# Transformer layer: ALiBi causal attention and top-2 mixture-of-experts feed-forward

A Trainium2 kernel in raw Bass, and a series of changes to it. Each change is traced through the code, then its result is given.

Tokens are normalised and projected to queries, keys and values, and queries and keys are cut into bf16 parts that travel through DRAM into the row stacks `qs` and `ks`. A loop over 16 groups of four heads runs 12 units per group: TensorE makes transposed scores in PSUM banks 0 to 3, ScalarE exponentiates them, GpSimd zeroes future keys on diagonals, and TensorE adds the products with the values in banks 6 and 7. One group ahead, `chunk` matmuls take turns in banks 4 and 5 so that VectorE can find each query's maximum, which `split_maxima` turns into stack rows. After the output projection, 72 slot tiles of 128 routed rows pass through gate, up and down matmuls, are scattered back by token, and are combined into `out`. Engines are ordered by counting semaphores; `s_chunk` and `s_read` count the turns of banks 4 and 5.

## The inputs

The reference program's inputs, by name, type and shape:

~~~text
L0_attn_x: float32 [4, 1024, 128]
L0_attn_Wq: float32 [128, 128]
L0_attn_bq: float32 [128]
L0_attn_Wk: float32 [128, 128]
L0_attn_bk: float32 [128]
L0_attn_Wv: float32 [128, 128]
L0_attn_bv: float32 [128]
L0_attn_Wo: float32 [128, 128]
L0_attn_bo: float32 [128]
L0_ffn_Wr: float32 [128, 8]
L0_ffn_Wg: float32 [8, 128, 512]
L0_ffn_Wu: float32 [8, 128, 512]
L0_ffn_Wd: float32 [8, 512, 128]
~~~

## The kernel

This version passes the check below. Parts that the changes do not touch are left out, as marked.

~~~python
import numpy as np
import concourse.bass as bass
from concourse import mybir
from contextlib import ExitStack
fp32 = mybir.dt.float32
bf16 = mybir.dt.bfloat16
i32 = mybir.dt.int32
u32 = mybir.dt.uint32
u16 = mybir.dt.uint16
ALU = mybir.AluOpType
ACT = mybir.ActivationFunctionType
AX = mybir.AxisListType
P = 128
B, T, C = 4, 1024, 128
H, HD = 16, 8
N = B * T
NT = N // P
BT = T // P
HG = 4
NHG = H // HG
G = B * NHG
HALF = T // 2
QT = HALF // P
PARTS = 3
SPLIT = PARTS * PARTS * HD
ROW_ONE = SPLIT
ROW_ZERO = ROW_ONE + PARTS
ROW_MAX = 99
ROWS = ROW_MAX + PARTS
STEP = 5
STEPS = (P - 1) // STEP
ROWS_DIAG = ROWS + STEPS
E, TOPK, HID = 8, 2, 512
HC = HID // P
SLOT_TILES = N * TOPK // P + E
ROW = C + 2
PAD = 8
NEG = -3.0e38
EPS = 1e-5
DEPTH_SCALE = 1.0 / np.sqrt(12)
UNITS = 12
SEQ0 = UNITS * HG + 1
SEQ = UNITS * HG + 2
class Count:
    def __init__(self, c, i=None, a=0):
        self.c, self.i, self.a = c, i, a
    def __add__(self, k):
        return Count(self.c + k, self.i, self.a)
    def __mul__(self, k):
        return Count(self.c * k, self.i, self.a * k)
    def __floordiv__(self, k):
        assert self.a % k == 0
        return Count(self.c // k, self.i, self.a // k)
    def __mod__(self, k):
        assert self.a % k == 0
        return self.c % k
    def v(self):
        return self.c if self.i is None else self.i * self.a + self.c
def max_unit(u):
    if u < 4:
        return u, 0, P * (u + 1), True
    if u < 8:
        return u, 0, HALF, False
    return u - 4, 1, P * (u - 7), True
def prob_unit(u):
    if u < 4:
        return 0, u, P * u, True
    if u < 8:
        return 1, u - 4, 0, False
    return 1, u - 4, P * (u - 8), True
def truncated_parts(a):
    parts, rest = [], a.astype(np.float32)
    for _ in range(PARTS):
        bits = rest.view(np.uint32) & np.uint32(0xFFFF0000)
        parts.append((bits >> 16).astype(np.uint16))
        rest = rest - bits.view(np.float32)
    return parts
def constants(nc):
    start = 2.0 ** (-2.0 ** -(np.log2(H) - 3))
    slopes = np.array([start * start ** i for i in range(H)], np.float32)
    bias = -slopes[:, None] * (T - 1 - np.arange(T, dtype=np.float32))[None, :]
    parts = np.stack(truncated_parts(bias), 1)
    parts = parts.reshape(NHG, HG, PARTS, T).transpose(0, 2, 1, 3)
    alibi = np.tile(parts, (B, 1, 1, 1))
    i = np.arange(P)
    causal = np.zeros((P, HALF), np.float32)
    causal[:, HALF - P:] = np.where(i[None, :] <= i[:, None], 0.0, NEG)
    edge = STEP * (1 + np.arange(STEPS))[:, None]
    fixed_q, fixed_k = np.zeros((2, ROWS_DIAG - ROW_ONE, P), np.uint16)
    one, huge = 0x3F80, 0xF149
    fixed_q[:PARTS] = one
    fixed_q[ROWS - ROW_ONE:] = np.where(i[None, :] < edge, one, 0)
    fixed_k[ROW_MAX - ROW_ONE:ROWS - ROW_ONE] = one
    fixed_k[ROWS - ROW_ONE:] = np.where(i[None, :] >= edge, huge, 0)
    before = np.where(i[:, None] < i[None, :], 0x3F80, 0).astype(np.uint16)
    return (nc.inline_tensor(np.ascontiguousarray(alibi), name="alibi_parts"),
            nc.inline_tensor(np.eye(P, dtype=np.float32), name="identity"),
            nc.inline_tensor(causal, name="causal_bias"),
            nc.inline_tensor(before, name="before_in_tile"),
            nc.inline_tensor(fixed_q, name="fixed_q"), nc.inline_tensor(fixed_k, name="fixed_k"))
def build(nc, x, Wq, bq, Wk, bk, Wv, bv, Wo, bo, Wr, Wg, Wu, Wd, out):
    alibi, eye, causal, before, fixed_q, fixed_k = [t.ap() for t in constants(nc)]
    q_split = nc.dram_tensor("q_split", [G, HG, (2 * PARTS - 1) * HD, T], bf16).ap()
    k_split = nc.dram_tensor("k_split", [G, HG, PARTS * HD, T], bf16).ap()
    slots = nc.dram_tensor("slots", [SLOT_TILES * P, ROW], fp32).ap()
    routed = nc.dram_tensor("routed", [N * TOPK + PAD * P, C], fp32).ap()
    ctx = ExitStack()
    with ctx:
        def sb(name, shape, dt=fp32):
            return ctx.enter_context(nc.sbuf_tensor(name, shape, dt))
        def sem(name):
            return ctx.enter_context(nc.semaphore(name))
        def sems(name, n=2):
            return [sem(f"{name}{i}") for i in range(n)]
        ps = ctx.enter_context(nc.psum_tensor("ps", [P, 8, HALF], fp32))
# ... lines 116 to 171 left out
        hid = [sb(f"hid{i}", [P, HID]) for i in range(2)]
        hid_t = [sb(f"hid_t{i}", [P, HID]) for i in range(2)]
        y_out = [sb(f"y_out{i}", [P, C]) for i in range(2)]
        y_idx = [sb(f"y_idx{i}", [P, 1], u32) for i in range(4)]
        heads = ot
        at_sb = hid
        xres = gate
        xbo = hid_t
        yres = [prob_sb[:, i * 2 * HALF:(i + 1) * 2 * HALF] for i in range(2)]
        fin = [prob_sb[:, (4 + i) * HALF:(5 + i) * HALF] for i in range(2)]
        s_const, s_bias, s_fixed, s_ones, s_pad, s_padded, s_iota = [sem("s_" + n) for n in (
            "const", "bias", "fixed", "ones", "pad", "padded", "iota")]
        s_x, s_rest, s_part2, s_part3, s_split = [sems("s_" + n) for n in ("x", "rest", "part2", "part3", "split")]
        s_xc, s_sq, s_var, s_std, s_ln, s_xn, s_xt_ps, s_xt, s_qk_ps, s_qk, s_v_ps, s_v, s_lg_ps, s_lg = [
            sem("s_" + n) for n in ("xc", "sq", "var", "std", "ln", "xn", "xt_ps", "xt", "qk_ps", "qk", "v_ps", "v",
                                    "lg_ps", "lg")]
        s_rt, s_gap, s_gap_exp, s_mask, s_count, s_meta, s_owner, s_weights = [sem("s_" + n) for n in (
            "rt", "gap", "gap_exp", "mask", "count", "meta", "owner", "weights")]
        s_load = [sems(f"s_load{i}_") for i in range(2)]
        s_chunk = sem("s_chunk")
        s_read = sem("s_read")
# ... lines 193 to 218 left out
        CONST = 12 * 16
        GROUP_LOAD = 7 * 16
        def wait_apart(eng, waited, count):
            eng.wait_ge(waited, count.v())
            if count.i is not None:
                eng.nop(nofuse=True)
        def loop_of_groups(eng, step, last):
            with eng.Fori(0, last // 2) as i:
                for k in range(2):
                    step(Count(1 + k, i, 2))
        def loop_of_slots(eng, step):
            for s in range(4):
                step(Count(s))
            with eng.Fori(0, SLOT_TILES // 4 - 2) as i:
                for k in range(4):
                    step(Count(4 + k, i, 4))
            for s in range(SLOT_TILES - 4, SLOT_TILES):
                step(Count(s))
        def turn0(g):
            return g * SEQ + SEQ0
        def chunk_turn(u, h):
            return HG * u + h + (u >= 2) + (u >= 5)
        MT1_TURN, MT0_TURN = 2 * HG, 5 * HG + 1
        @block.sync
        def _(sp):
            for b in range(2):
                sp.dma_start(xb[b].rearrange("p (j c) -> p j c", c=C),
                             x[b].rearrange("(j p) c -> p j c", p=P)).then_inc(s_x[b], 16)
            for dst, src in ((ident[:, :], eye), (wq_sb[:, :], Wq), (wk_sb[:, :], Wk), (wv_sb[:, :], Wv),
                             (wo_sb[:, :], Wo), (wr_sb[:, :], Wr), (before_sb[:, :].bitcast(u16), before),
                             (causal_sb[:, :], causal),
                             (bias_qk[:, 0:1], bq.rearrange("(c a) -> c a", a=1)),
                             (bias_qk[:, 1:2], bk.rearrange("(c a) -> c a", a=1)),
                             (bv_row[:, :], bv.rearrange("(a c) -> a c", a=1).to_broadcast([P, C])),
                             (bo_row[:, :], bo.rearrange("(a c) -> a c", a=1).to_broadcast([P, C]))):
                sp.dma_start(dst, src).then_inc(s_const, 16)
            def next_tokens(b):
                sp.wait_ge(s_xc, b - 1)
                sp.dma_start(xb[b % 2].rearrange("p (j c) -> p j c", c=C),
                             x[b].rearrange("(j p) c -> p j c", p=P)).then_inc(s_x[b % 2], 16)
            sp.wait_ge(s_pad, 2)
            for i in range(SLOT_TILES // PAD):
                sp.dma_start(slots[i * PAD * P:(i + 1) * PAD * P, :].rearrange("(j p) c -> p j c", p=P),
                             padrow[:, :, :]).then_inc(s_padded, 16)
            for stacks, fixed in ((qs, fixed_q), (ks, fixed_k)):
                for par in range(2):
                    sp.dma_start(stacks[par][ROW_ONE:ROWS_DIAG, :, :, :].rearrange("r f h t -> r (f h t)")
                                 .rearrange("r (m t) -> r m t", t=P).bitcast(u16),
                                 fixed.unsqueeze(1).to_broadcast([ROWS_DIAG - ROW_ONE, 2 * HG * QT, P])
                                 ).then_inc(s_fixed, 16)
            for b in range(B):
                if b + 2 < B:
                    next_tokens(b + 2)
                for s, dst in enumerate((q_split, k_split)):
                    sp.wait_ge(s_part3[s], b + 1)
                    mine = dst[b * NHG:(b + 1) * NHG].rearrange("g h r t -> (g h) r t")
                    for k in range(2 * PARTS - 1 if s == 0 else PARTS):
                        sp.dma_start(mine[:, k * HD:(k + 1) * HD, :],
                                     split[b % 2][:, s, k % PARTS, :]).then_inc(s_split[b % 2], 16)
            for i in range(2):
                sp.wait_ge(s_split[i], 8 * 16 * (B // 2))
            def load(g, hf):
                par = g % 2
                gi = g.v()
                lo = hf * HALF
                done = s_load[par][hf]
                for i in range(PARTS):
                    rows = slice(i * PARTS * HD, (i + 1) * PARTS * HD)
                    sp.dma_start(qs[par][rows, hf, :, :],
                                 q_split[bass.ds(gi, 1), :, i * HD:(i + PARTS) * HD, lo:lo + HALF]
                                 .rearrange("g h r t -> r (g h) t")).then_inc(done, 16)
                    sp.dma_start(ks[par][rows, hf, :, :],
                                 k_split[bass.ds(gi, 1), :, :, lo:lo + HALF]
                                 .rearrange("g h r t -> r (g h) t")).then_inc(done, 16)
                sp.dma_start(ks[par][ROW_ONE:ROW_ZERO, hf, :, :].bitcast(u16),
                             alibi[bass.ds(gi, 1), :, :, lo:lo + HALF]
                             .rearrange("g i h t -> i (g h) t")).then_inc(done, 16)
            def place_maxima(g, hf):
                sp.wait_ge(s_mt, (g * 2 + (hf + 1)).v())
                for i in range(PARTS):
                    dst = qs[g % 2][ROW_MAX + i:ROW_MAX + i + 1, hf, :, :].rearrange("p h t -> p (h t)")
                    sp.dma_start(dst.rearrange("p (m t) -> p m t", t=P), mt[hf][:, i, :]).then_inc(s_mrow[hf], 16)
            sp.wait_ge(s_fixed, 4 * 16)
            for g in range(2):
                for hf in range(2):
                    load(Count(g), hf)
            place_maxima(Count(0), 0)
            def step(g, loads=True, maxima=True):
                place_maxima(g, 1)
                if maxima:
                    place_maxima(g + 1, 0)
                if loads:
                    sp.wait_ge(s_score, (g * 24 + 16).v())
                    load(g + 2, 0)
                    sp.wait_ge(s_score, (g * 24 + 24).v())
                    load(g + 2, 1)
            step(Count(0))
            loop_of_groups(sp, step, G - 4)
            sp.wait_ge(s_lg_ps, B)
            for e in range(E):
                sp.dma_start(wg_sb[:, e * HID:(e + 1) * HID], Wg[e]).then_inc(s_weights, 16)
                sp.dma_start(wu_sb[:, e * HID:(e + 1) * HID], Wu[e]).then_inc(s_weights, 16)
                sp.dma_start(wd_sb[:, e * HID:(e + 1) * HID].rearrange("p (j c) -> p j c", c=C),
                             Wd[e].rearrange("(j p) c -> p j c", p=P)).then_inc(s_weights, 16)
            step(Count(G - 3))
            step(Count(G - 2), loads=False)
            step(Count(G - 1), loads=False, maxima=False)
            for n in range(NT // QT):
                if n >= 2:
                    sp.wait_ge(s_xbo, n - 1)
                b, hf = divmod(n, 2)
                sp.dma_start(xres[n % 2][:, :].rearrange("p (j c) -> p j c", c=C),
                             x[b, hf * HALF:(hf + 1) * HALF].rearrange("(j p) c -> p j c", p=P)
                             ).then_inc(s_xres[n % 2], 16)
            sp.wait_ge(s_padded, 16 * (SLOT_TILES // PAD))
            for r in range(TOPK):
                sp.wait_ge(s_scatter[r], 16 * NT)
            def rows(s):
                if s.a or s.c >= 4:
                    sp.wait_ge(s_y, (s + -3).v())
                    sp.wait_ge(s_yidx, (s + -3).v())
                at = s.v() * P if s.a == 0 else s.i * (s.a * P) + s.c * P
                sp.dma_start(row_in[s % 4][:, :], slots[bass.ds(at, P), :]).then_inc(s_row[s % 4], 16)
            for s in range(4):
                rows(Count(s))
# ... lines 344 to 355 left out
        def _(pool):
            nc.gpsimd.memset(padrow[:, :, :], 0.0).then_inc(s_pad, 1)
            pool.wait_ge(s_pad, 1)
            nc.gpsimd.iota(padrow[:, :, C + 1], pattern=[[P, PAD]], base=N * TOPK, channel_multiplier=1,
                           allow_small_or_imprecise_dtypes=True).then_inc(s_pad, 1)
            nc.gpsimd.memset(ones_bf[:, :], 1.0).then_inc(s_ones, 1)
            for i in range(2):
                nc.gpsimd.memset(vs[i][:, :, :, :], 0.0).then_inc(s_ones, 1)
            pool.wait_ge(s_ones, 3)
            for i in range(2):
                nc.gpsimd.memset(vs[i][:, :, :, HD:HD + 1], 1.0).then_inc(s_ones, 1)
            nc.gpsimd.iota(eidx[:, :], pattern=[[0, NT], [1, E]], base=0, channel_multiplier=0,
                           allow_small_or_imprecise_dtypes=True).then_inc(s_iota, 1)
            nc.gpsimd.iota(tile_no[:, :], pattern=[[1, SLOT_TILES]], base=0, channel_multiplier=0,
                           allow_small_or_imprecise_dtypes=True).then_inc(s_iota, 1)
            nc.gpsimd.iota(meta[:, :, :, 1], pattern=[[TOPK * P, NT], [1, TOPK]], base=0, channel_multiplier=TOPK,
                           allow_small_or_imprecise_dtypes=True).then_inc(s_iota, 1)
            for b in range(B):
                parts = split[b % 2][:, 1]
# ... lines 375 to 382 left out
            def copy_values(g):
                gi = g.v()
                at = gi * (BT * HG * HD)
                nc.gpsimd.tensor_copy(vs[g % 2][:, :, :, 0:HD].rearrange("p j c d -> p (j c) d"),
                                      vall[:, bass.ds(at, BT * HG * HD)].rearrange("p (m d) -> p m d", d=HD)
                                      ).then_inc(s_vcopy, 1)
# ... lines 389 to 404 left out
            def step(g, values=True):
                if values:
                    if g.a or g.c:
                        wait_apart(pool, s_pv, g * UNITS)
                    copy_values(g + 1)
                diagonal = 0
                for u in range(UNITS):
                    if prob_unit(u)[3]:
                        diagonal += 1
                        wait_apart(pool, s_exp, g * 24 + (2 * u + 2))
                        first = prob[u % 2][:, :, 0:P]
                        nc.gpsimd.affine_select(out=first, in_=first, compare_op=ALU.is_ge, fill=0.0, base=0,
                                                pattern=[[0, HG], [1, P]], channel_multiplier=-1).then_inc(s_causal, 1)
                    elif u == 4:
                        for k in range(2):
                            for r in range(TOPK):
                                scatter(g, k, r)
# ... lines 422 to 431 left out
            def put(s):
                pool.wait_ge(s_yidx, (s + 1).v())
                wait_apart(pool, s_y, s + 1)
                pool.indirect_dma_start(routed[:, :], bass.IndirectOffsetOnAxis(ap=y_idx[s % 4][:, :], axis=0),
                                        y_out[s % 2][:, :], None).then_inc(s_routed[s % 2], 16)
            loop_of_slots(pool, put)
        @block.scalar
        def _(act):
# ... lines 440 to 442 left out
            def norm(b):
                act.wait_ge(s_xc, b + 1)
                if b:
                    act.wait_ge(s_var, b)
                nc.scalar.activation(sq, xn[:, b * T:(b + 1) * T], ACT.Square).then_inc(s_sq, 1)
                act.wait_ge(s_var, b + 1)
                if b:
                    act.wait_ge(s_xn, b)
                nc.scalar.activation(stat[:, 2, :], stat[:, 1, :], ACT.Sqrt).then_inc(s_std, 1)
# ... lines 452 to 473 left out
            def take_out(g, hf):
                act.wait_ge(s_pv, (g * UNITS + (4 if hf == 0 else UNITS)).v())
                nc.scalar.copy(ot[hf][:, :], ps[:, 6 + hf, :]).then_inc(s_ocopy, 1)
            def step(g):
                for u in range(UNITS):
                    q0 = prob_unit(u)[2]
                    n = HALF - q0
                    if g.a or g.c or u >= 2:
                        act.wait_ge(s_pv, (g * UNITS + (u - 1)).v())
                    for pair in range(2):
                        act.wait_ge(s_score, (g * 24 + (2 * u + pair + 1)).v())
                        nc.scalar.activation(prob[u % 2][:, 2 * pair:2 * pair + 2, 0:n],
                                             ps[:, 2 * pair:2 * pair + 2, 0:n], ACT.Exp).then_inc(s_exp, 1)
                    if u == 0 and (g.a or g.c):
                        take_out(g + -1, 1)
                    if u == 4:
                        take_out(g, 0)
# ... lines 491 to 499 left out
            def copy_row(s):
                act.wait_ge(s_row_ps, (s + 1).v())
                nc.scalar.copy(row_t[s % 2][:, :], ps[:, 4 + s % 2, 0:P]).then_inc(s_row_t, 1)
            def silu(s):
                act.wait_ge(s_gate_ps, (s + 1).v())
                if s.a or s.c >= 2:
                    act.wait_ge(s_hid, (s + -1).v())
                nc.scalar.activation(gate[s % 2][:, :], ps[:, s % 2, :], ACT.Silu).then_inc(s_gate, 1)
            def weigh(s):
                act.wait_ge(s_y_ps, (s + 1).v())
                if s.a or s.c >= 2:
                    act.wait_ge(s_routed[s % 2], (s // 2 * 16).v())
                nc.scalar.activation(y_out[s % 2][:, :], ps[:, 4 + s % 2, P:2 * P], ACT.Copy,
                                     scale=row_in[s % 4][:, C:C + 1]).then_inc(s_y, 1)
            act.wait_ge(s_res, NT // QT)
            copy_row(Count(0))
            silu(Count(0))
            copy_row(Count(1))
            def expert(s):
                peeled = not s.a
                if not peeled or s.c + 1 < SLOT_TILES:
                    silu(s + 1)
                if not peeled or s.c >= 1:
                    weigh(s + -1)
                if not peeled or s.c + 2 < SLOT_TILES:
                    copy_row(s + 2)
            loop_of_slots(act, expert)
            weigh(Count(SLOT_TILES - 1))
            for n in range(NT // QT):
                act.wait_ge(s_fin, n + 1)
                b, hf = divmod(n, 2)
                act.dma_start(out[b, hf * HALF:(hf + 1) * HALF].rearrange("(j p) c -> p j c", p=P),
                              fin[n % 2].rearrange("p (j c) -> p j c", c=C)).then_inc(s_out[n % 2], 16)
            for i in range(2):
                act.wait_ge(s_out[i], 16 * (NT // QT // 2))
        @block.vector
        def _(dve):
            chain = [0]
            def link(ins):
                chain[0] += 1
                ins.then_inc(s_ln, 1)
                dve.wait_ge(s_ln, chain[0])
            inv, var, std, r, t = [stat[:, i, :] for i in range(5)]
            def col(a):
                return a.unsqueeze(2).to_broadcast([P, BT, C])
            def tiles(a):
                return a.rearrange("p (j c) -> p j c", c=C)
            def norm(b):
                dve.wait_ge(s_x[b % 2], 16 * (b // 2 + 1))
                link(nc.vector.tensor_reduce(inv, tiles(xb[b % 2]), AX.X, ALU.add))
                link(nc.vector.tensor_scalar(t, inv, 1.0 / C, None, ALU.mult))
                mine = tiles(xn[:, b * T:(b + 1) * T])
# ... lines 552 to 563 left out
            def split_queries(b):
                parts = split[b % 2][:, 0]
                dve.wait_ge(s_qk, 4 * b + 2)
                nc.vector.tensor_tensor(rest[0], full[0], parts[:, 0, :], ALU.subtract).then_inc(s_rest[0], 1)
                dve.wait_ge(s_rest[0], b + 1)
                nc.vector.tensor_copy(parts[:, 1, :], rest[0]).then_inc(s_part2[0], 1)
                dve.wait_ge(s_part2[0], b + 1)
                nc.vector.tensor_tensor(parts[:, 2, :], rest[0], parts[:, 1, :], ALU.subtract).then_inc(s_part3[0], 1)
            def values(b):
                dve.wait_ge(s_v_ps, b + 1)
                dst = vall[:, b * T:(b + 1) * T].rearrange("p (g j c) -> p j g c", g=NHG, j=BT)
                for i in range(2):
                    for j in range(4):
                        last = nc.vector.tensor_tensor(
                            dst[:, 4 * i + j],
                            ps[:, 6 + i, j * P:(j + 1) * P].rearrange("p (g c) -> p g c", g=NHG),
                            bv_row[:, :].rearrange("p (g c) -> p g c", g=NHG), ALU.add)
                    last.then_inc(s_v, 1)
                dve.wait_ge(s_lg_ps, b + 1)
                nc.vector.tensor_copy(logits[:, b * BT * E:(b + 1) * BT * E], ps[:, 0, 0:BT * E]).then_inc(s_lg, 1)
            norm(0)
            dve.wait_ge(s_const, CONST)
            for b in range(B):
                if b + 1 < B:
# ... lines 588 to 590 left out
            def by_token(a):
                return a.rearrange("p (n e) -> p n e", e=E)
            def over_e(a):
                return a.unsqueeze(2).to_broadcast([P, NT, E])
# ... lines 595 to 599 left out
            def top(values, best, pick):
                link(nc.vector.tensor_reduce(best, values, AX.X, ALU.max))
                link(nc.vector.tensor_tensor(hit, values, over_e(best), ALU.is_equal))
                link(nc.vector.scalar_tensor_tensor(work, hit, -float(E), ei, ALU.mult, ALU.add))
                link(nc.vector.tensor_reduce(idx, work, AX.X, ALU.min))
                link(nc.vector.tensor_scalar(idx, idx, float(E), None, ALU.add))
                link(nc.vector.tensor_tensor(pick, ei, over_e(idx), ALU.is_equal))
# ... lines 607 to 648 left out
            nc.vector.tensor_scalar(owner_i[:, :], owner_f[:, :], float(E - 1), None, ALU.min).then_inc(s_owner, 1)
            def read_chunk(g, turn, u, h):
                qt, kh, n, diagonal = max_unit(u)
                dst = mx_late[:, :] if kh else mx[:, qt // QT, :]
                dst = dst[:, h * QT + qt % QT:h * QT + qt % QT + 1]
                src = ps[:, 4 + turn % 2, 0:n]
                if diagonal:
                    wait_apart(dve, s_chunk, turn + 1)
                else:
                    dve.wait_ge(s_chunk, (turn + 1).v())
                if diagonal:
                    ins = nc.vector.tensor_tensor_reduce(out=junk[turn % 2][:, 0:n], in0=src, in1=causal_sb[:, HALF - n:HALF],
                                                         scale=1.0, scalar=NEG, op0=ALU.add, op1=ALU.max,
                                                         accum_out=dst)
                else:
                    ins = nc.vector.tensor_reduce(dst, src, AX.X, ALU.max)
                ins.then_inc(s_read, 1)
            def join_maxima(g, turn):
                dve.wait_ge(s_read, turn.v())
                nc.vector.tensor_tensor(mx_all[:, :], mx[:, 1, :], mx_late[:, :], ALU.max).then_inc(s_mx, 1)
            def split_maxima(g, hf, turn):
                event = g * 2 + hf
                dve.wait_ge(s_chunk, (turn + 1).v())
                if g.a or g.c:
                    dve.wait_ge(s_mrow[hf], (g * (PARTS * 16)).v())
                src = ps[0:HG * QT, 4 + turn % 2, 0:P]
                dst = mt[hf]
                nc.vector.tensor_scalar(dst[:, 0, :], src, -1.0, None, ALU.mult).then_inc(s_mpart, 1)
                dve.wait_ge(s_mpart, (event * 2 + 1).v())
                nc.vector.scalar_tensor_tensor(mrest[:, :], src, -1.0, dst[:, 0, :], ALU.mult,
                                               ALU.subtract).then_inc(s_read, 1)
                dve.wait_ge(s_read, (turn + 1).v())
                nc.vector.tensor_copy(dst[:, 1, :], mrest[:, :]).then_inc(s_mpart, 1)
                dve.wait_ge(s_mpart, (event * 2 + 2).v())
                nc.vector.tensor_tensor(dst[:, 2, :], mrest[:, :], dst[:, 1, :], ALU.subtract).then_inc(s_mt, 1)
            def divide(g, hf):
                dve.wait_ge(s_ot, (g * 2 + (hf + 1)).v())
                src = ps[:, 6 + hf, :].rearrange("p (m w) -> p m w", w=32)
                nc.vector.reciprocal(rden[:, hf, :], src[:, :, HD]).then_inc(s_rden, 1)
                dve.wait_ge(s_rden, (g * 2 + (hf + 1)).v())
                at = g.v() * (BT * HG * HD) + hf * P
                nc.vector.tensor_tensor(attn[:, bass.ds(at, P)].rearrange("p (m d) -> p m d", d=HD),
                                        src[:, :, 0:HD],
                                        rden[:, hf, :].unsqueeze(2).to_broadcast([P, HG * QT, HD]),
                                        ALU.mult).then_inc(s_norm, 1)
            for u in range(UNITS):
                for h in range(HG):
                    read_chunk(Count(0), Count(HG * u + h), u, h)
            join_maxima(Count(0), Count(UNITS * HG))
            split_maxima(Count(0), 0, Count(UNITS * HG))
            def step(g, ahead=True):
                turn = turn0(g)
                for u in range(UNITS):
                    if ahead:
                        for h in range(HG):
                            read_chunk(g + 1, turn + chunk_turn(u, h), u, h)
                    if u == 1:
                        split_maxima(g, 1, turn + (MT1_TURN if ahead else 0))
                    if u == 2 and (g.a or g.c):
                        divide(g + -1, 1)
                    if u == 4 and ahead:
                        split_maxima(g + 1, 0, turn + MT0_TURN)
                    if u == 6:
                        divide(g, 0)
                if ahead:
                    join_maxima(g + 1, turn + SEQ)
# ... lines 715 to 718 left out
            for r in range(TOPK):
                dve.wait_ge(s_scatter[r], 16 * NT)
            dve.wait_ge(s_norm, 2 * G)
            def gather_heads(n):
                b, hf = divmod(n, 2)
                if n >= 2:
                    dve.wait_ge(s_at_ps, n - 1)
                src = attn[:, b * T:(b + 1) * T].rearrange("p (g j c) -> p j g c", g=NHG, j=BT)
                dst = heads[n % 2][:, :].rearrange("p (j g c) -> p j g c", j=QT, g=NHG)
                nc.vector.tensor_copy(dst, src[:, hf * QT:(hf + 1) * QT]).then_inc(s_heads, 1)
# ... lines 729 to 736 left out
            def multiply(s):
                dve.wait_ge(s_gate, (s + 1).v())
                dve.wait_ge(s_up_ps, (s + 1).v())
                if s.a or s.c >= 2:
                    dve.wait_ge(s_hid_ps, (s + -1).v())
                nc.vector.tensor_tensor(hid[s % 2][:, :], ps[:, 2 + s % 2, :], gate[s % 2][:, :],
                                        ALU.mult).then_inc(s_hid, 1)
# ... lines 744 to 767 left out
        def _(pe):
            pe.wait_ge(s_const, CONST)
            for b in range(B):
# ... lines 771 to 774 left out
                for j in range(BT):
                    last = nc.tensor.transpose(ps[:, j // 4, (j % 4) * P:(j % 4 + 1) * P],
                                               xn[:, b * T + j * C:b * T + (j + 1) * C], ident[:, :])
                    if j % 4 == 3:
                        last.then_inc(s_xt_ps, 1)
                pe.wait_ge(s_xt, 2 * b + 2)
                for s, w in enumerate((wq_sb, wk_sb)):
                    if b:
                        pe.wait_ge(s_qk, 4 * (b - 1) + 2 * s + 2)
                    for i in range(2):
                        last = nc.tensor.matmul(ps[:, 2 + 2 * s + i, :], w[:, :],
                                                xt[b % 2][:, i * HALF:(i + 1) * HALF], start=True, stop=True)
                    last.then_inc(s_qk_ps, 1)
                if b:
                    pe.wait_ge(s_v, 2 * b)
                for j in range(BT):
                    last = nc.tensor.matmul(ps[:, 6 + j // 4, (j % 4) * P:(j % 4 + 1) * P],
                                            xt[b % 2][:, j * P:(j + 1) * P], wv_sb[:, :], start=True, stop=True)
                last.then_inc(s_v_ps, 1)
                for j in range(BT):
                    last = nc.tensor.matmul(ps[:, 0, j * E:(j + 1) * E], xt[b % 2][:, j * P:(j + 1) * P],
                                            wr_sb[:, :], start=True, stop=True)
                last.then_inc(s_lg_ps, 1)
            pe.wait_ge(s_mask, 1)
            pe.wait_ge(s_ones, 1)
            nc.tensor.matmul(ps[:, 0, 0:NT * E], before_sb[:, :], mask_bf[:, :], start=True, stop=True)
            nc.tensor.matmul(ps[:, 1, 0:NT * E], ones_bf[:, :], mask_bf[:, :], start=True, stop=True
                             ).then_inc(s_count, 1)
            def chunk(g, turn, u, h):
                qt, kh, n, _ = max_unit(u)
                if turn.a or turn.c >= 2:
                    pe.wait_ge(s_read, (turn + -1).v())
                nc.tensor.matmul(ps[:, 4 + turn % 2, 0:n],
                                 qs[g % 2][0:ROW_MAX, qt // QT, h, (qt % QT) * P:(qt % QT + 1) * P],
                                 ks[g % 2][0:ROW_MAX, kh, h, 0:n], start=True, stop=True).then_inc(s_chunk, 1)
            def wait_stacks(g, u):
                if u in (0, 4):
                    pe.wait_ge(s_load[g % 2][u // 4], (g // 2 * GROUP_LOAD + GROUP_LOAD).v())
            def transpose_maxima(src, turn):
                pe.wait_ge(s_read, (turn + -1).v())
                nc.tensor.transpose(ps[0:HG * QT, 4 + turn % 2, 0:P], src, ident[:, :]).then_inc(s_chunk, 1)
            def scores(g, u, pair):
                hf, kt, q0, diagonal = prob_unit(u)
                if pair == 0 and u in (0, 4):
                    pe.wait_ge(s_mrow[u // 4], (g * (PARTS * 16) + PARTS * 16).v())
                if g.a or g.c or u:
                    pe.wait_ge(s_exp, (g * 24 + (2 * u + pair - 1)).v())
                pieces = [(ROWS_DIAG, q0, q0 + P)] * diagonal + [(ROWS, q0 + P * diagonal, HALF)]
                for h in (2 * pair, 2 * pair + 1):
                    for rows, lo, hi in pieces:
                        if lo < hi:
                            last = nc.tensor.matmul(ps[:, h, lo - q0:hi - q0],
                                                    ks[g % 2][0:rows, kt // QT, h, (kt % QT) * P:(kt % QT + 1) * P],
                                                    qs[g % 2][0:rows, hf, h, lo:hi], start=True, stop=True)
                last.then_inc(s_score, 1)
            def products(g, u):
                hf, kt, q0, diagonal = prob_unit(u)
                if diagonal:
                    pe.wait_ge(s_causal, (g * 8 + (u + 1 if u < 4 else u - 3)).v())
                else:
                    pe.wait_ge(s_exp, (g * 24 + (2 * u + 2)).v())
                if u == 0:
                    pe.wait_ge(s_vcopy, (g + 1).v())
                if u in (0, 4) and (g.a or g.c):
                    pe.wait_ge(s_norm, (g * 2 + (-1 if u == 0 else 0)).v())
                for h in range(HG):
                    last = nc.tensor.matmul(ps[32 * h:32 * h + 32, 6 + hf, q0:HALF], vs[g % 2][:, kt, h, :],
                                            prob[u % 2][:, h, 0:HALF - q0], start=(kt == 0),
                                            stop=(kt == (QT - 1 if hf == 0 else BT - 1)))
                last.then_inc(s_pv, 1)
            def transpose_result(g, hf):
                pe.wait_ge(s_ocopy, (g * 2 + (hf + 1)).v())
                for j in range(QT):
                    last = nc.tensor.transpose(ps[:, 6 + hf, j * P:(j + 1) * P], ot[hf][:, j * P:(j + 1) * P],
                                               ident[:, :])
                last.then_inc(s_ot, 1)
            pe.wait_ge(s_ones, 5)
            pe.wait_ge(s_fixed, 4 * 16)
            for u in range(UNITS):
                wait_stacks(Count(0), u)
                for h in range(HG):
                    chunk(Count(0), Count(HG * u + h), u, h)
            pe.wait_ge(s_read, 4 * HG)
            transpose_maxima(mx[:, 0, :], Count(UNITS * HG))
            pe.wait_ge(s_meta, 1)
            for pair in range(2):
                scores(Count(0), 0, pair)
            def step(g, ahead=True):
                turn = turn0(g)
                for u in range(UNITS):
                    for pair in range(2):
                        if u + 1 < UNITS:
                            scores(g, u + 1, pair)
                        elif ahead:
                            scores(g + 1, 0, pair)
                        if ahead:
                            if pair == 0:
                                wait_stacks(g + 1, u)
                            for h in (2 * pair, 2 * pair + 1):
                                chunk(g + 1, turn + chunk_turn(u, h), u, h)
                    if u == 1:
                        pe.wait_ge(s_mx, (g + 1).v())
                        transpose_maxima(mx_all[:, :], turn + (MT1_TURN if ahead else 0))
                    if u == 2 and (g.a or g.c):
                        transpose_result(g + -1, 1)
                    if u == 4 and ahead:
                        pe.wait_ge(s_read, (turn + (chunk_turn(3, HG - 1) + 1)).v())
                        transpose_maxima(mx[:, 0, :], turn + MT0_TURN)
                    if u == 6:
                        transpose_result(g, 0)
                    products(g, u)
            step(Count(0))
            loop_of_groups(pe, step, G - 2)
            step(Count(G - 1), ahead=False)
            transpose_result(Count(G - 1), 1)
            for n in range(NT // QT):
                if n == 0:
                    pe.wait_ge(s_exp, 24 * G)
                if n >= 2:
                    pe.wait_ge(s_at, n - 1)
                pe.wait_ge(s_heads, n + 1)
                for j in range(QT):
                    last = nc.tensor.transpose(ps[:, n % 2, j * P:(j + 1) * P], heads[n % 2][:, j * P:(j + 1) * P],
                                               ident[:, :])
                last.then_inc(s_at_ps, 1)
                pe.wait_ge(s_at, n + 1)
                if n >= 2:
                    pe.wait_ge(s_res, n - 1)
                for j in range(QT):
                    last = nc.tensor.matmul(ps[:, 2 + n % 2, j * P:(j + 1) * P],
                                            at_sb[n % 2][:, j * P:(j + 1) * P], wo_sb[:, :], start=True, stop=True)
                last.then_inc(s_wo, 1)
            pe.wait_ge(s_owner, 1)
            pe.wait_ge(s_weights, 3 * E * 16)
            pe.wait_ge(s_res, NT // QT)
            def expert_of(s):
                return pe.value_load(owner_i[0:1, bass.ds(s.v(), 1)], min_val=0, max_val=E - 1)
            def transpose_row(s):
                pe.wait_ge(s_row[s % 4], (s // 4 * 16 + 16).v())
                if s.a or s.c >= 2:
                    pe.wait_ge(s_row_t, (s + -1).v())
                nc.tensor.transpose(ps[:, 4 + s % 2, 0:P], row_in[s % 4][:, 0:C], ident[:, :]).then_inc(s_row_ps, 1)
            def gate_up(s):
                e = expert_of(s)
                pe.wait_ge(s_row_t, (s + 1).v())
                if s.a or s.c >= 2:
                    pe.wait_ge(s_hid, (s + -1).v())
                nc.tensor.matmul(ps[:, s % 2, :], row_t[s % 2][:, :], wg_sb[:, bass.ds(e * HID, HID)],
                                 start=True, stop=True).then_inc(s_gate_ps, 1)
                nc.tensor.matmul(ps[:, 2 + s % 2, :], row_t[s % 2][:, :], wu_sb[:, bass.ds(e * HID, HID)],
                                 start=True, stop=True).then_inc(s_up_ps, 1)
            def transpose_hidden(s):
                pe.wait_ge(s_hid, (s + 1).v())
                if s.a or s.c >= 2:
                    pe.wait_ge(s_hid_t, (s + -1).v())
                for j in range(HC):
                    last = nc.tensor.transpose(ps[:, 6 + s % 2, j * P:(j + 1) * P],
                                               hid[s % 2][:, j * P:(j + 1) * P], ident[:, :])
                last.then_inc(s_hid_ps, 1)
            def down(s):
                e = expert_of(s)
                pe.wait_ge(s_hid_t, (s + 1).v())
                if s.a or s.c >= 2:
                    pe.wait_ge(s_y, (s + -1).v())
                for j in range(HC):
                    last = nc.tensor.matmul(ps[:, 4 + s % 2, P:2 * P], hid_t[s % 2][:, j * P:(j + 1) * P],
                                            wd_sb[:, bass.ds(e * HID + j * C, C)], start=(j == 0), stop=(j == HC - 1))
                last.then_inc(s_y_ps, 1)
            transpose_row(Count(0))
            gate_up(Count(0))
            transpose_row(Count(1))
            def expert(s):
                peeled = not s.a
                if not peeled or s.c + 1 < SLOT_TILES:
                    gate_up(s + 1)
                transpose_hidden(s)
                if not peeled or s.c >= 1:
                    down(s + -1)
                if not peeled or s.c + 2 < SLOT_TILES:
                    transpose_row(s + 2)
            loop_of_slots(pe, expert)
            down(Count(SLOT_TILES - 1))
_INS = ['L0_attn_x', 'L0_attn_Wq', 'L0_attn_bq', 'L0_attn_Wk', 'L0_attn_bk', 'L0_attn_Wv', 'L0_attn_bv',
        'L0_attn_Wo', 'L0_attn_bo', 'L0_ffn_Wr', 'L0_ffn_Wg', 'L0_ffn_Wu', 'L0_ffn_Wd']
def kernel(**inputs):
# ... lines 960 to 965 left out
    for name in _INS:
        a = _np.ascontiguousarray(inputs[name])
        arrays[f"in_{name}"] = a
        args.append(nc.dram_tensor(f"in_{name}", a.shape, _mybir.dt.from_np(a.dtype), kind="ExternalInput").ap())
    out = nc.dram_tensor("out_0", (B, T, C), _mybir.dt.float32, kind="ExternalOutput").ap()
# ... lines 971 to 974 left out
~~~

## The check

Each version is built for the chip and then run in the instruction-level simulator with its race detector on. The run must end, and the outputs must be finite and agree with the reference within bounds. A version can fail by a data race (a PSUM bank conflict among them), a semaphore race, a deadlock, NaN or inf, wrong values, a read of memory that it has not written, or a refusal by the build. The simulator fills memory that was never written with NaN and refuses most reads of bytes that still belong to an earlier tile.

## Change 1, to the kernel above

~~~diff
--- before.py
+++ after.py
@@ -24,11 +24,10 @@
 PARTS = 3
 SPLIT = PARTS * PARTS * HD
 ROW_ONE = SPLIT
-ROW_ZERO = ROW_ONE + PARTS
-ROW_MAX = 99
-ROWS = ROW_MAX + PARTS
-STEP = 5
-STEPS = (P - 1) // STEP
+ROW_MAX = SPLIT + PARTS
+ROWS = SPLIT + 2 * PARTS
+STEP = 4
+STEPS = P // STEP - 1
 ROWS_DIAG = ROWS + STEPS
 E, TOPK, HID = 8, 2, 512
 HC = HID // P
@@ -86,20 +85,16 @@
     causal = np.zeros((P, HALF), np.float32)
     causal[:, HALF - P:] = np.where(i[None, :] <= i[:, None], 0.0, NEG)
     edge = STEP * (1 + np.arange(STEPS))[:, None]
-    fixed_q, fixed_k = np.zeros((2, ROWS_DIAG - ROW_ONE, P), np.uint16)
-    one, huge = 0x3F80, 0xF149
-    fixed_q[:PARTS] = one
-    fixed_q[ROWS - ROW_ONE:] = np.where(i[None, :] < edge, one, 0)
-    fixed_k[ROW_MAX - ROW_ONE:ROWS - ROW_ONE] = one
-    fixed_k[ROWS - ROW_ONE:] = np.where(i[None, :] >= edge, huge, 0)
+    stairs_q = np.where(i[None, :] < edge, 0x3F80, 0).astype(np.uint16)
+    stairs_k = np.where(i[None, :] >= edge, 0xF149, 0).astype(np.uint16)
     before = np.where(i[:, None] < i[None, :], 0x3F80, 0).astype(np.uint16)
     return (nc.inline_tensor(np.ascontiguousarray(alibi), name="alibi_parts"),
             nc.inline_tensor(np.eye(P, dtype=np.float32), name="identity"),
             nc.inline_tensor(causal, name="causal_bias"),
             nc.inline_tensor(before, name="before_in_tile"),
-            nc.inline_tensor(fixed_q, name="fixed_q"), nc.inline_tensor(fixed_k, name="fixed_k"))
+            nc.inline_tensor(stairs_q, name="stairs_q"), nc.inline_tensor(stairs_k, name="stairs_k"))
 def build(nc, x, Wq, bq, Wk, bk, Wv, bv, Wo, bo, Wr, Wg, Wu, Wd, out):
-    alibi, eye, causal, before, fixed_q, fixed_k = [t.ap() for t in constants(nc)]
+    alibi, eye, causal, before, stairs_q, stairs_k = [t.ap() for t in constants(nc)]
     q_split = nc.dram_tensor("q_split", [G, HG, (2 * PARTS - 1) * HD, T], bf16).ap()
     k_split = nc.dram_tensor("k_split", [G, HG, PARTS * HD, T], bf16).ap()
     slots = nc.dram_tensor("slots", [SLOT_TILES * P, ROW], fp32).ap()
@@ -178,9 +173,10 @@
         xres = gate
         xbo = hid_t
         yres = [prob_sb[:, i * 2 * HALF:(i + 1) * 2 * HALF] for i in range(2)]
-        fin = [prob_sb[:, (4 + i) * HALF:(5 + i) * HALF] for i in range(2)]
-        s_const, s_bias, s_fixed, s_ones, s_pad, s_padded, s_iota = [sem("s_" + n) for n in (
-            "const", "bias", "fixed", "ones", "pad", "padded", "iota")]
+        acc = prob_sb[:, 4 * HALF:5 * HALF]
+        fin = [prob_sb[:, (5 + i) * HALF:(6 + i) * HALF] for i in range(2)]
+        s_const, s_bias, s_stairs, s_ones, s_stack_ones, s_pad, s_padded, s_iota = [sem("s_" + n) for n in (
+            "const", "bias", "stairs", "ones", "stack_ones", "pad", "padded", "iota")]
         s_x, s_rest, s_part2, s_part3, s_split = [sems("s_" + n) for n in ("x", "rest", "part2", "part3", "split")]
         s_xc, s_sq, s_var, s_std, s_ln, s_xn, s_xt_ps, s_xt, s_qk_ps, s_qk, s_v_ps, s_v, s_lg_ps, s_lg = [
             sem("s_" + n) for n in ("xc", "sq", "var", "std", "ln", "xn", "xt_ps", "xt", "qk_ps", "qk", "v_ps", "v",
@@ -260,12 +256,6 @@
             for i in range(SLOT_TILES // PAD):
                 sp.dma_start(slots[i * PAD * P:(i + 1) * PAD * P, :].rearrange("(j p) c -> p j c", p=P),
                              padrow[:, :, :]).then_inc(s_padded, 16)
-            for stacks, fixed in ((qs, fixed_q), (ks, fixed_k)):
-                for par in range(2):
-                    sp.dma_start(stacks[par][ROW_ONE:ROWS_DIAG, :, :, :].rearrange("r f h t -> r (f h t)")
-                                 .rearrange("r (m t) -> r m t", t=P).bitcast(u16),
-                                 fixed.unsqueeze(1).to_broadcast([ROWS_DIAG - ROW_ONE, 2 * HG * QT, P])
-                                 ).then_inc(s_fixed, 16)
             for b in range(B):
                 if b + 2 < B:
                     next_tokens(b + 2)
@@ -290,7 +280,7 @@
                     sp.dma_start(ks[par][rows, hf, :, :],
                                  k_split[bass.ds(gi, 1), :, :, lo:lo + HALF]
                                  .rearrange("g h r t -> r (g h) t")).then_inc(done, 16)
-                sp.dma_start(ks[par][ROW_ONE:ROW_ZERO, hf, :, :].bitcast(u16),
+                sp.dma_start(ks[par][ROW_ONE:ROW_MAX, hf, :, :].bitcast(u16),
                              alibi[bass.ds(gi, 1), :, :, lo:lo + HALF]
                              .rearrange("g i h t -> i (g h) t")).then_inc(done, 16)
             def place_maxima(g, hf):
@@ -298,7 +288,12 @@
                 for i in range(PARTS):
                     dst = qs[g % 2][ROW_MAX + i:ROW_MAX + i + 1, hf, :, :].rearrange("p h t -> p (h t)")
                     sp.dma_start(dst.rearrange("p (m t) -> p m t", t=P), mt[hf][:, i, :]).then_inc(s_mrow[hf], 16)
-            sp.wait_ge(s_fixed, 4 * 16)
+            for stacks, stairs in ((qs, stairs_q), (ks, stairs_k)):
+                for par in range(2):
+                    sp.dma_start(stacks[par][ROWS:ROWS_DIAG, :, :, :].rearrange("r f h t -> r (f h t)")
+                                 .rearrange("r (m t) -> r m t", t=P).bitcast(u16),
+                                 stairs.unsqueeze(1).to_broadcast([STEPS, 2 * HG * QT, P])).then_inc(s_stairs, 16)
+            sp.wait_ge(s_stack_ones, 4)
             for g in range(2):
                 for hf in range(2):
                     load(Count(g), hf)
@@ -539,6 +534,9 @@
                 chain[0] += 1
                 ins.then_inc(s_ln, 1)
                 dve.wait_ge(s_ln, chain[0])
+            for i in range(2):
+                nc.vector.memset(qs[i][64:ROWS, :, :, :], 1.0).then_inc(s_stack_ones, 1)
+                nc.vector.memset(ks[i][64:ROWS, :, :, :], 1.0).then_inc(s_stack_ones, 1)
             inv, var, std, r, t = [stat[:, i, :] for i in range(5)]
             def col(a):
                 return a.unsqueeze(2).to_broadcast([P, BT, C])
@@ -849,7 +847,7 @@
                                                ident[:, :])
                 last.then_inc(s_ot, 1)
             pe.wait_ge(s_ones, 5)
-            pe.wait_ge(s_fixed, 4 * 16)
+            pe.wait_ge(s_stairs, 4 * 16)
             for u in range(UNITS):
                 wait_stacks(Count(0), u)
                 for h in range(HG):
~~~

The change packs the stack rows closer, sets `STEP` to 4, fills the rows of ones by VectorE memsets, loads only the stairs by DMA, and moves `fin`. Two things are to be checked: whether the memsets of rows 64 to `ROWS` finish before `load` and `place_maxima` write there, and whether every row that `chunk` and `scores` contract pairs the intended values of `qs` and `ks`.

`SPLIT` is 72, so `ROW_MAX` is 75, `ROWS` 78 and `ROWS_DIAG` 78 + 31 = 109. Four VectorE memsets cover rows 64 to 77 of both `qs` and both `ks`, raising `s_stack_ones` to 4. The sync queue runs `sp.wait_ge(s_stack_ones, 4)` ahead of its first `load` (rows 0 to 71, and 72 to 74 of `ks`) and first `place_maxima` (rows 75 to 77 of `qs`), so each overwrite follows the ones, and TensorE reads them behind `s_load`. The stairs fill rows 78 to 108, which neither touches, and TensorE waits for them with `pe.wait_ge(s_stairs, 4 * 16)`.

`chunk` contracts rows 0 to 74: the split parts, then ones in `qs` against ALiBi in `ks`. `scores` adds rows 75 to 77, maxima in `qs` against ones in `ks`. Diagonal pieces add 31 stairs with edges 4, 8 to 124: a key four or more past its query crosses an edge and gains about -1e30, finite even 31 times over. Nearer future keys are zeroed by `affine_select`.

`fin` takes columns 2560 to 3583 of `prob_sb`, above `yres` at 0 to 2047.

Verdict: it passes the check.

Result: the version passed the check.

## Change 2, on top of change 1

~~~diff
--- before.py
+++ after.py
@@ -173,8 +173,7 @@
         xres = gate
         xbo = hid_t
         yres = [prob_sb[:, i * 2 * HALF:(i + 1) * 2 * HALF] for i in range(2)]
-        acc = prob_sb[:, 4 * HALF:5 * HALF]
-        fin = [prob_sb[:, (5 + i) * HALF:(6 + i) * HALF] for i in range(2)]
+        fin = [prob_sb[:, (4 + i) * HALF:(5 + i) * HALF] for i in range(2)]
         s_const, s_bias, s_stairs, s_ones, s_stack_ones, s_pad, s_padded, s_iota = [sem("s_" + n) for n in (
             "const", "bias", "stairs", "ones", "stack_ones", "pad", "padded", "iota")]
         s_x, s_rest, s_part2, s_part3, s_split = [sems("s_" + n) for n in ("x", "rest", "part2", "part3", "split")]
@@ -932,8 +931,6 @@
             def down(s):
                 e = expert_of(s)
                 pe.wait_ge(s_hid_t, (s + 1).v())
-                if s.a or s.c >= 2:
-                    pe.wait_ge(s_y, (s + -1).v())
                 for j in range(HC):
                     last = nc.tensor.matmul(ps[:, 4 + s % 2, P:2 * P], hid_t[s % 2][:, j * P:(j + 1) * P],
                                             wd_sb[:, bass.ds(e * HID + j * C, C)], start=(j == 0), stop=(j == HC - 1))
~~~

The change removes the wait on `s_y` from `down`, drops the name `acc`, and moves `fin` one `HALF` lower in `prob_sb`. Two things are to be checked: whether the waits left in the slot loop order `weigh(s - 2)` before `down(s)` rewrites its columns, and whether the same order holds for the last `down`, issued after `loop_of_slots`.

`down(s)` writes columns 128 to 255 of bank 4 + s % 2, which `weigh(s - 2)` reads. In TensorE's `expert(s)`, `gate_up(s + 1)` precedes `down(s - 1)` and waits for `s_row_t` at s + 2, hence for `copy_row(s + 1)`. ScalarE queues that copy in `expert(s - 1)`, behind `weigh(s - 2)`, and the PSUM page of the Trainium skill gives its queue as strict FIFO. So `weigh(s - 3)`, which `down(s - 1)` needs, has finished. At s = 71 `gate_up(72)` is skipped, but `gate_up(71)` waited for `copy_row(71)`, queued behind `weigh(68)`, enough for `down(70)`.

`down(71)` follows the loop and needs `weigh(69)`, in bank 5. TensorE's newest tie to ScalarE comes through `transpose_hidden(71)`: `s_hid` at 72 follows `multiply(71)`, which waited for `silu(71)`. In ScalarE's `expert(70)`, `weigh(69)` stands behind `silu(71)` and may still be waiting on `s_routed[1]` for the scatter of tile 67. The wait left in `down`, on `s_hid_t`, concerns the transposed hidden tile. TensorE therefore writes bank 5 with no order against ScalarE's read.

Verdict: it fails with a data race.

Result: the version failed with a data race.

~~~text
PsumBankConflict: PSUM bank conflict (core 0): PE WRITE(ps) and the earlier Activation READ(ps) both use PSUM bank 5, partitions 0-31, and nothing orders them: the earlier instruction is Activation instruction #672 and engine PE is only synchronized with Activation instructions through #671. Two engines may not access one 2048-byte PSUM bank within the same 32-partition quadrant at the same time, reads included and whether or not their bytes overlap (here partitions 0-127 on Activation and 0-127 on PE): the bank is one single-ported RAM per partition and the hardware does not arbitrate. On trn2 the NEFF runs to completion and NRT reports TRAINIUM_NC_ERROR_TYPE_PSUM_COLLISION (NRT_EXEC_COMPLETED_WITH_ERR, code 1004), a colliding read can return corrupted data and a colliding Activation or DVE write is mostly dropped; measured for every pairing of a PE write, an Activation read or write and a DVE read or write in one block, clean across quadrants and across banks. Order the two with a semaphore wait, or put them on different banks. (neuron-cc's scheduler fences such pairs, in a pass concourse does not run; Tile serializes the accesses to each PSUM bank.)
[cut]
~~~

## Change 3, to the kernel above

~~~diff
--- before.py
+++ after.py
@@ -303,23 +303,34 @@
                 for hf in range(2):
                     load(Count(g), hf)
             place_maxima(Count(0), 0)
-            def step(g, loads=True, maxima=True):
+            def expert_weights(g):
+                e = (g + -1).v()
+                at = e * HID
+                sp.dma_start(wg_sb[:, bass.ds(at, HID)],
+                             Wg[bass.ds(e, 1)].rearrange("e c h -> c (e h)")).then_inc(s_weights, 16)
+                sp.dma_start(wu_sb[:, bass.ds(at, HID)],
+                             Wu[bass.ds(e, 1)].rearrange("e c h -> c (e h)")).then_inc(s_weights, 16)
+                sp.dma_start(wd_sb[:, bass.ds(at, HID)].rearrange("p (j c) -> p j c", c=C),
+                             Wd[bass.ds(e, 1)].rearrange("e (j p) c -> p (e j) c", p=P)).then_inc(s_weights, 16)
+            def step(g, loads=True, maxima=True, weights=False):
                 place_maxima(g, 1)
                 if maxima:
                     place_maxima(g + 1, 0)
+                if weights:
+                    expert_weights(g)
                 if loads:
                     sp.wait_ge(s_score, (g * 24 + 16).v())
                     load(g + 2, 0)
                     sp.wait_ge(s_score, (g * 24 + 24).v())
                     load(g + 2, 1)
             step(Count(0))
-            loop_of_groups(sp, step, G - 4)
             sp.wait_ge(s_lg_ps, B)
-            for e in range(E):
-                sp.dma_start(wg_sb[:, e * HID:(e + 1) * HID], Wg[e]).then_inc(s_weights, 16)
-                sp.dma_start(wu_sb[:, e * HID:(e + 1) * HID], Wu[e]).then_inc(s_weights, 16)
-                sp.dma_start(wd_sb[:, e * HID:(e + 1) * HID].rearrange("p (j c) -> p j c", c=C),
-                             Wd[e].rearrange("(j p) c -> p j c", p=P)).then_inc(s_weights, 16)
+            with sp.Fori(0, E // 2) as i:
+                for k in range(2):
+                    step(Count(1 + k, i, 2), weights=True)
+            with sp.Fori(E // 2, (G - 4) // 2) as i:
+                for k in range(2):
+                    step(Count(1 + k, i, 2))
             step(Count(G - 3))
             step(Count(G - 2), loads=False)
             step(Count(G - 1), loads=False, maxima=False)
~~~

The change loads one expert's weights in each of groups 1 to 8, inside a split sync-queue loop, in place of loading all of them after the loop. Two things are to be checked: whether the two `Fori` loops visit each group and each expert exactly once, and whether nothing still uses the bytes of `wg_sb`, `wu_sb` and `wd_sb` when the loads now run.

`G` is 16 and `E` is 8. `step(Count(0))` takes group 0; the first `Fori` has i = 0 to 3, and `Count(1 + k, i, 2)` gives groups 1 to 8; the second has i = 4 and 5, giving 9 to 12; groups 13 to 15 follow. `expert_weights` uses e = g - 1, so experts 0 to 7 each load once, at column e * 512. Eight times three DMAs of 16 make 384, the full count of `pe.wait_ge(s_weights, 3 * E * 16)`.

`sp.wait_ge(s_lg_ps, B)` stands ahead of the first weight load, so TensorE's projections are over. Group 0 has waited for `s_score` at 24, which needs ScalarE's `s_exp` in the group loop. Group 1's `place_maxima` calls wait for `s_mt` at 4 and 5, which VectorE raises inside its own group 1. The first phase is thus finished on these engines, and GpSimd's key parts were awaited through `s_part3[1]` ahead of `load`.

The loop's buffers are not shared either: the kernel above issues these loads ahead of `step(Count(G - 3))`, unordered with groups 13 to 15, which use both parities of `qs`, `ks`, `vs` and `prob` and still copy from `vall`. The new loads wait for nothing later, so no circle forms.

Verdict: it passes the check.

Result: the version passed the check.

## Change 4, to the kernel above

~~~diff
--- before.py
+++ after.py
@@ -237,8 +237,8 @@
         def turn0(g):
             return g * SEQ + SEQ0
         def chunk_turn(u, h):
-            return HG * u + h + (u >= 2) + (u >= 5)
-        MT1_TURN, MT0_TURN = 2 * HG, 5 * HG + 1
+            return HG * u + h + (u >= 1) + (u >= 5)
+        MT1_TURN, MT0_TURN = HG, 5 * HG + 1
         @block.sync
         def _(sp):
             for b in range(2):
@@ -702,7 +702,7 @@
                     if ahead:
                         for h in range(HG):
                             read_chunk(g + 1, turn + chunk_turn(u, h), u, h)
-                    if u == 1:
+                    if u == 0:
                         split_maxima(g, 1, turn + (MT1_TURN if ahead else 0))
                     if u == 2 and (g.a or g.c):
                         divide(g + -1, 1)
@@ -827,21 +827,28 @@
                                                     ks[g % 2][0:rows, kt // QT, h, (kt % QT) * P:(kt % QT + 1) * P],
                                                     qs[g % 2][0:rows, hf, h, lo:hi], start=True, stop=True)
                 last.then_inc(s_score, 1)
-            def products(g, u):
+            def products(g, u, piece):
                 hf, kt, q0, diagonal = prob_unit(u)
-                if diagonal:
-                    pe.wait_ge(s_causal, (g * 8 + (u + 1 if u < 4 else u - 3)).v())
-                else:
-                    pe.wait_ge(s_exp, (g * 24 + (2 * u + 2)).v())
-                if u == 0:
-                    pe.wait_ge(s_vcopy, (g + 1).v())
-                if u in (0, 4) and (g.a or g.c):
-                    pe.wait_ge(s_norm, (g * 2 + (-1 if u == 0 else 0)).v())
+                lo = q0 + piece * 2 * P
+                hi = min(lo + 2 * P, HALF)
+                if lo >= HALF:
+                    return
+                if piece == 0:
+                    if diagonal:
+                        pe.wait_ge(s_causal, (g * 8 + (u + 1 if u < 4 else u - 3)).v())
+                    else:
+                        pe.wait_ge(s_exp, (g * 24 + (2 * u + 2)).v())
+                    if u == 0:
+                        pe.wait_ge(s_vcopy, (g + 1).v())
+                    if u in (0, 4) and (g.a or g.c):
+                        pe.wait_ge(s_norm, (g * 2 + (-1 if u == 0 else 0)).v())
                 for h in range(HG):
-                    last = nc.tensor.matmul(ps[32 * h:32 * h + 32, 6 + hf, q0:HALF], vs[g % 2][:, kt, h, :],
-                                            prob[u % 2][:, h, 0:HALF - q0], start=(kt == 0),
+                    last = nc.tensor.matmul(ps[32 * h:32 * h + 32, 6 + hf, lo:hi], vs[g % 2][:, kt, h, :],
+                                            prob[u % 2][:, h, lo - q0:hi - q0],
+                                            start=(kt == 0 and piece == 0),
                                             stop=(kt == (QT - 1 if hf == 0 else BT - 1)))
-                last.then_inc(s_pv, 1)
+                if hi == HALF:
+                    last.then_inc(s_pv, 1)
             def transpose_result(g, hf):
                 pe.wait_ge(s_ocopy, (g * 2 + (hf + 1)).v())
                 for j in range(QT):
@@ -862,17 +869,20 @@
             def step(g, ahead=True):
                 turn = turn0(g)
                 for u in range(UNITS):
+                    if ahead:
+                        wait_stacks(g + 1, u)
                     for pair in range(2):
+                        if ahead:
+                            chunk(g + 1, turn + chunk_turn(u, pair), u, pair)
                         if u + 1 < UNITS:
                             scores(g, u + 1, pair)
                         elif ahead:
                             scores(g + 1, 0, pair)
+                    for piece in range(2):
                         if ahead:
-                            if pair == 0:
-                                wait_stacks(g + 1, u)
-                            for h in (2 * pair, 2 * pair + 1):
-                                chunk(g + 1, turn + chunk_turn(u, h), u, h)
-                    if u == 1:
+                            chunk(g + 1, turn + chunk_turn(u, 2 + piece), u, 2 + piece)
+                        products(g, u, piece)
+                    if u == 0:
                         pe.wait_ge(s_mx, (g + 1).v())
                         transpose_maxima(mx_all[:, :], turn + (MT1_TURN if ahead else 0))
                     if u == 2 and (g.a or g.c):
@@ -882,7 +892,6 @@
                         transpose_maxima(mx[:, 0, :], turn + MT0_TURN)
                     if u == 6:
                         transpose_result(g, 0)
-                    products(g, u)
             step(Count(0))
             loop_of_groups(pe, step, G - 2)
             step(Count(G - 1), ahead=False)
~~~

The change moves the `mx_all` transpose and its `split_maxima` to unit 0, cuts `products` into two column pieces, and interleaves `chunk` calls with `scores` and those pieces. Two things are to be checked: whether `start` on piece 0 alone leaves piece 1's columns to begin a fresh sum, and whether TensorE and VectorE take the turns of `chunk_turn`, `MT1_TURN` and `MT0_TURN` in one order.

`start=(kt == 0 and piece == 0)` is true in units 0 and 4, where `q0` is 0: piece 0 writes columns 0 to 255, piece 1 columns 256 to 511. The PSUM page of the Trainium skill says that a starting matmul clears the written bits of the whole bank in the quadrants it writes, here head h's 32 partitions of bank 6 or 7. Piece 1 finds clear bits and overwrites; the `chunk` in between writes bank 4 or 5. Later units find set bits and add. For every `q0` exactly one piece ends at `HALF`, so `s_pv` rises once per unit.

Unit 0 has offsets 0 to 3, `MT1_TURN` is 4, units 1 to 4 have 5 to 20, `MT0_TURN` is 21, and units 5 to 11 have 22 to 49: 50 in all, equal to `SEQ`. TensorE issues heads 0 to 3, then the transposes at `u == 0` and `u == 4`; VectorE reads four heads, then calls `split_maxima` at those same units. The transpose in unit 0 waits for `s_mx` at g + 1, raised by `join_maxima` before VectorE enters that step, so no circle forms.

Verdict: it passes the check.

Result: the version passed the check.

## Change 5, on top of change 4

~~~diff
--- before.py
+++ after.py
@@ -702,7 +702,7 @@
                     if ahead:
                         for h in range(HG):
                             read_chunk(g + 1, turn + chunk_turn(u, h), u, h)
-                    if u == 0:
+                    if u == 1:
                         split_maxima(g, 1, turn + (MT1_TURN if ahead else 0))
                     if u == 2 and (g.a or g.c):
                         divide(g + -1, 1)
~~~

The change moves VectorE's `split_maxima(g, 1, ...)` from unit 0 to unit 1, leaving TensorE's transpose and `MT1_TURN` as they are. Two things are to be checked: whether `split_maxima` reads its bank before the `chunk` two turns later may write it, and whether its wait for `s_read` at `turn + 1` still covers its own write of `mrest`.

Let t be `turn0(g)`. TensorE issues turns t to t + 3, the transpose at t + 4, then unit 1's chunks at t + 5 to t + 8. VectorE now reads t to t + 3, then t + 5 to t + 8, and only then calls `split_maxima` for t + 4. The chunk at t + 6 shares the bank of t + 4 and waits for `s_read` at t + 5. VectorE's read of t + 5 is the fifth increment of the step and satisfies it, so the chunk overwrites the transposed maxima unread.

When `split_maxima` starts, eight reads have brought `s_read` to t + 8. It writes `mrest` with `.then_inc(s_read, 1)` and then runs `dve.wait_ge(s_read, (turn + 1).v())`, which asks for t + 5. That wait is already met, so the `tensor_copy` reads `mrest` with no wait on its writer. The VectorE page of the Trainium skill says that back-to-back instructions there can read stale data, so the chip is exposed too.

The overwritten maxima are a second fault, but ordered by semaphores: they show only in the values computed, while the unguarded read of `mrest` stops the check beforehand.

Verdict: it fails with a data race.

Result: the version failed with a data race.

~~~text
RaceCondition: Single-core race (core 0)
READ(mrest) without proper synchronization with prior op WRITE(mrest) which is DVE instruction #235, but this READ is only synchronized with DVE instructions through #234.
Prior Instruction I-2107 : DVE TensorScalarPtr wait:S[s_mpart]>=3 out=[dt.float32@mrest_set:[[128, 16], [1, 128]]] in=[dt.float32@ps_set+2560:[[4096, 16], [1, 128]], -1, dt.bfloat16@mt1_set:[[384, 16], [1, 128]]] op0=AluOpType.mult reverse0=False op1=AluOpType.subtract reverse1=False apply_transpose=False is_tensor_scalar_addr=False is_scalar_tensor_tensor=True is_tensor_tensor_scan=False negate_second_output=False  update:S[s_read]++1
Current Instruction I-2109 : DVE TensorCopy wait:S[s_read]>=54 out=[dt.bfloat16@mt1_set+128:[[384, 16], [1, 128]]] in=[dt.float32@mrest_set:[[128, 16], [1, 128]]]  update:S[s_mpart]++1
~~~
